# A change to a kernel

A Trainium2 kernel in raw Bass. Each change is traced through the code before it is run; then its result is given, and at the end why.

## The inputs

The reference program's inputs, by name, type and shape:

~~~text
L0_attn_x: float32 [8, 512, 128]
L0_attn_Wq: float32 [128, 128]
L0_attn_bq: float32 [128]
L0_attn_Wk: float32 [128, 128]
L0_attn_bk: float32 [128]
L0_attn_Wv: float32 [128, 128]
L0_attn_bv: float32 [128]
L0_attn_Wo: float32 [128, 128]
L0_attn_bo: float32 [128]
L0_ffn_W1: float32 [8, 128, 512]
L0_ffn_b1: float32 [8, 512]
L0_ffn_W2: float32 [8, 512, 128]
L0_ffn_b2: float32 [8, 128]
L0_ffn_Wr: float32 [128, 8]
L0_ffn_br: float32 [8]
L1_attn_Wq: float32 [128, 128]
L1_attn_Wk: float32 [128, 128]
L1_attn_Wv: float32 [128, 128]
L1_attn_Wo: float32 [128, 128]
L1_ffn_router_w: float32 [16, 128]
L1_ffn_router_b: float32 [16]
L1_ffn_w1: float32 [16, 128, 512]
L1_ffn_b1: float32 [16, 512]
L1_ffn_w2: float32 [16, 512, 128]
L1_ffn_b2: float32 [16, 128]
~~~

## The kernel

This version passes the check below. Parts that the changes do not touch are left out, as marked.

~~~python
from contextlib import ExitStack
import concourse.bass as bass
import numpy as np
from concourse import mybir
ALU = mybir.AluOpType
ACT = mybir.ActivationFunctionType
F32 = mybir.dt.float32
BF16 = mybir.dt.bfloat16
I32 = mybir.dt.int32
U32 = mybir.dt.uint32
AX_X = mybir.AxisListType.X
P = 128
D = 128
BATCHES, SEQ = 8, 512
TOKENS = BATCHES * SEQ
NT = TOKENS // P
GT = SEQ // P
# ... lines 18 to 23 left out
CAPACITY = -(-5 * TOKENS * 2 // (4 * 16))
E0, S0 = 8, 2
E1, S1 = 16, CAPACITY // P
MOE = [dict(E=E0, S=S0, tiles=TOKENS * 2 // (S0 * P) + E0 - 1), dict(E=E1, S=S1, tiles=E1)]
assert CAPACITY == S1 * P
SLOTS = max(m["tiles"] * m["S"] * P for m in MOE)
PAIRS = 2 * TOKENS
REGION = TOKENS + S0 * P
# ... lines 32 to 42 stand in the diff
WROW = FC * P + FC * D + FC + D
FFN0, ATTN, FFN1, LINATTN = range(4)
SUBLAYERS = [FFN0, ATTN, FFN0, FFN1, LINATTN, FFN1]
# ... lines 46 to 56 left out
EARLY = 8
LATE = 16
# ... lines 59 to 64 stand in the diff
    for name, n in [("ident", P), ("before", P), ("ones", P), ("tokid", NT), ("eoff", E1),
                    ("region", E1), ("tile", MOE[0]["tiles"]),
                    ("of_expert", E0), ("tile_at", 2), ("looked_up", 2),
                    ("trash", SLOTS // P), ("blockmask", D), ("headmask", HEADS),
                    ("rope_c", SEQ), ("rope_s", SEQ)]:
# ... lines 70 to 72 left out
def constants():
# ... lines 74 to 85 left out
    put("tile", np.arange(MOE[0]["tiles"]))
    put("of_expert", (p % E0)[:, None] == np.arange(E0)[None, :])
    put("tile_at", (p // E0)[:, None] * (S0 * P) + np.array([S0 * P - 1, 0])[None, :])
    put("looked_up", np.stack([(p % E0) * (REGION // (S0 * P)) + p // E0 - SPARE_ROW, p % E0], 1))
    put("trash", PAIRS + np.arange(SLOTS // P)[None, :] * P + p[:, None])
# ... lines 91 to 93 left out
    ang = (np.arange(SEQ, dtype=np.float32)[:, None] * inv[None, :]).astype(np.float32).astype(np.float64)
# ... lines 95 to 99 left out
WEIGHTS = [("r0", E0), ("rb0", GT * E0), ("wq", D), ("wqr", D), ("wk", D), ("wkr", D), ("wv", D), ("wo", D),
           ("lq", D), ("lkv", 2 * D), ("lo", D), ("r1", E1),
           ("bq", 1), ("bqr", 1), ("bk", 1), ("bkr", 1), ("bv", D), ("bo", D),
# ... lines 103 to 109 left out
def build(nc, x_in, cst_in, w_in, ex0_in, ex1_in, out):
# ... lines 111 to 114 left out
    with ctx:
        def sb(name, shape, dt=F32):
            return ctx.enter_context(nc.sbuf_tensor(name, shape, dt))
        def sem(name):
            return ctx.enter_context(nc.semaphore(name))
        X = sb("X", [P, NT, D])
# ... lines 121 to 128 left out
        XT = sb("XT", [P, 2, SEQ])
        PS = ctx.enter_context(nc.psum_tensor("PS", [P, 8 * 512], F32))
        def bank(n, a=0, b=512):
            return PS[:, 512 * n + a:512 * n + b]
# ... lines 133 to 141 left out
        class Carver:
            def __init__(self):
                self.at = 0
            def __call__(self, shape, dt=F32, rows=P):
# ... lines 146 to 149 left out
                v = arena[0:rows, self.at:self.at + n]
# ... lines 151 to 158 left out
        cv = Carver()
# ... lines 160 to 164 left out
        SUM = cv([2, E1], BF16)
        SUMF = cv([E1])
        R1 = cv([20, NT])
        SLOT = cv([2, NT], U32)
# ... lines 169 to 175 stand in the diff
        RKB = cv([2, GT * E0])
        shared = cv.at
        XR = cv([2, NT, ROW])
        WE = cv([RING, WROW])
# ... lines 180 to 188 stand in the diff
        YF = cv([2, NT, D])
        cv = Carver()
        cv.at = shared
        QS = cv([QK_RING, 4, SEQ], BF16)
        KS = cv([QK_RING, 4, SEQ], BF16)
        QH = cv([HI_RING, 2, SEQ], BF16)
        KH = cv([HI_RING, 2, SEQ], BF16)
        PT = cv([2, 4, GT, SEQ])
# ... lines 197 to 201 left out
        OT = cv([SEQ])
        RD = cv([GT, 4])
        AO = cv([GT, D])
        AT = cv([SEQ])
        QF = cv([2, SEQ])
        QT = cv([2, SEQ])
        QR = cv([2, SEQ])
        QP = cv([PARTS, 2, SEQ], BF16)
        cv = Carver()
        cv.at = behind
        LQM = cv([2, SEQ])
        LQE = cv([2, SEQ])
        LQF = cv([2, SEQ])
# ... lines 215 to 222 left out
        LAT = cv([2, SEQ])
        ZERO = sb("ZERO", [P, S0, ROW])
        ones_bf = sb("ones_bf", [P, P], BF16)
        before_bf = sb("before_bf", [P, P], BF16)
        LOOK = sb("LOOK", [P, 2, P], BF16)
        BUFS = [nc.dram_tensor("dispatched0", (E0 * REGION + SPARE, ROW), F32).ap(),
# ... lines 229 to 235 stand in the diff
        s_xs, s_tr, s_xt = sem("xs_ready"), sem("xs_transposed"), sem("xt_ready")
        s_row = sem("rows_copied")
        s_batch = [sem(f"batch_dispatched{u}") for u in range(2)]
# ... lines 239 to 243 left out
        s_counts, s_tiles, s_tails = sem("counts_done"), sem("tiles_ready"), sem("tails_cleared")
        s_slot, s_disp = sem("slots_ready"), sem("rows_dispatched")
        s_early, s_sum0 = sem("early_rows_dispatched"), sem("early_choices_summed")
        s_counts0, s_tiles0 = sem("early_counts_done"), sem("full_tiles_ready")
        s_xp = [sem(f"tile_rows_in{r}") for r in range(RING)]
        s_we = [sem(f"expert_in{r}") for r in range(RING)]
# ... lines 250 to 256 stand in the diff
        s_yl, s_ys = [sem(f"last_y_loaded{c}") for c in range(NG // 2)], sem("last_y_scaled")
# ... lines 258 to 270 left out
        s_va, s_fill = sem("v_copied"), sem("stack_filled")
# ... lines 272 to 292 left out
        def ffn_of(L):
            return sum(k in (FFN0, FFN1) for k in SUBLAYERS[:L])
        FFNS = [k for k in SUBLAYERS if k in (FFN0, FFN1)]
        def moe_of(f):
            return MOE[0 if FFNS[f] == FFN0 else 1]
        def first_kind(f):
            return sum(k == FFN0 for k in FFNS[:f])
        TILES0 = [sum(moe_of(j)["tiles"] for j in range(f)) for f in range(len(FFNS) + 1)]
        def rounds(f, r):
# ... lines 302 to 309 stand in the diff
            n = chunks_held(S)
            at = 2048 // n * (q % n)
            return PS[:, at:at + S * P]
        def fused(L):
            return L == 0 or SUBLAYERS[L - 1] in (FFN0, FFN1) and SUBLAYERS[L] in FUSED
        def under_attention(L):
            return L > 0 and SUBLAYERS[L - 1] == ATTN
        def hidden_route(L):
            return L > 0 and SUBLAYERS[L - 1] in (ATTN, LINATTN)
        def rows0(L):
            return NG * sum(k in (ATTN, LINATTN) for k in SUBLAYERS[:L])
        def routed_before(L):
# ... lines 322 to 328 stand in the diff
            def __init__(self, eng, s):
# ... lines 330 to 339 left out
        @block.sync
# ... lines 341 to 347 stand in the diff
                    sp.dma_start(WT[:, 0:ROUTER], w_in[:, 0:ROUTER]).then_inc(s_wr, 16)
# ... lines 349 to 351 left out
            for a in range(E0 * REGION, E0 * REGION + SPARE, S0 * P):
                sp.dma_start(BUFS[0][a:a + S0 * P, :].rearrange("(p r) c -> p r c", p=P),
                             ZERO[:, :, :]).then_inc(s_spare, 16)
            def fetch(L, i, u):
                f = ffn_of(L)
                src = YK[0:PAIRS, :].rearrange("(k t p) c -> p k t c", k=2, p=P)
                if not (isinstance(i, int) and i == 0):
                    sp.wait_ge(s_comb, i * 2 + (f * NG + u - 1))
                for k in range(2):
                    sp.dma_start(YC[:, u, k], src[:, k, bass.ds(i * (2 * GT) + u * GT, GT), :])\
# ... lines 362 to 369 left out
            def store_keys(b, n):
                sp.dma_start(QKD[b, 1, PARTS * n:PARTS * n + PARTS].rearrange("a r t -> r a t"),
                             QP[:, n, 1, :].unsqueeze(1).to_broadcast((P, PARTS, SEQ))).then_inc(s_qd, 16)
# ... lines 373 to 379 left out
            def moe(L):
# ... lines 381 to 383 left out
                m, T0 = moe_of(f), TILES0[ffn_of(L)]
                S, tiles, ex = m["S"], m["tiles"], ex_in[SUBLAYERS[L] == FFN1]
                buf = BUFS[0 if S == S0 else 1]
                def where(tau):
                    if S == S0:
                        row = sp.value_load(TS[0:1, bass.ds(tau, 1)], min_val=0, max_val=E0 * REGION + SPARE - S0 * P)
                        e = sp.value_load(ET[0:1, bass.ds(tau, 1)], min_val=0, max_val=E0 - 1)
                        return row, e
                    return tau * REGION, tau
                def rows_in(r, row):
                    sp.dma_start(XP[:, r, 0:S, :], buf[bass.ds(row, S * P), :]
                                 .rearrange("(j p) c -> p j c", p=P)).then_inc(s_xp[r], 16)
                def expert_in(r, e):
                    sp.dma_start(WE[:, r, :], ex[bass.ds(e, 1)].rearrange("o p n -> p (o n)"))\
                      .then_inc(s_we[r], 16)
                def clear_tail(e):
                    end = sp.value_load(CNT[0:1, e:e + 1], min_val=e * REGION, max_val=e * REGION + TOKENS)
                    sp.dma_start(buf[bass.ds(end, S0 * P), :].rearrange("(p r) c -> p r c", p=P),
                                 ZERO[:, :, :]).then_inc(s_tails, 16)
                if S == S0:
                    sp.wait_ge(s_tiles0, first_kind(f) + 1)
                if under_attention(L):
                    sp.wait_ge(s_od, NG)
                if S == S1:
# ... lines 408 to 431 stand in the diff
                    sp.wait_ge(s_yc, T0 + tau - (RING - 1))
# ... lines 433 to 440 stand in the diff
                    rows_in(r, row)
                    if S == S0:
                        expert_in(r, e)
                whole = tiles // RING - 1
# ... lines 445 to 447 left out
                for c in range(RING * (whole + 1), tiles):
# ... lines 449 to 455 stand in the diff
                        fetch(L, 0, 0)
# ... lines 457 to 459 left out
            def attention(L):
# ... lines 461 to 465 left out
                def load(G):
                    b, g, r, z = G // 4, G % 4, G % QK_RING, G % HI_RING
                    q, k = [QKD[b, w].rearrange("a (d h) t -> (a d) (h t)", h=HEADS) for w in range(2)]
                    own = slice(4 * g * SEQ, 4 * (g + 1) * SEQ)
                    upper = slice((4 * g + 2) * SEQ, 4 * (g + 1) * SEQ)
# ... lines 471 to 484 left out
                def clear(e):
                    sp.dma_start(BUFS[1][e * REGION:e * REGION + CAPACITY, :].rearrange("(p r) c -> p r c", p=P),
                                 ZERO[:, 0:1, :].to_broadcast((P, S1, ROW))).then_inc(s_cleared, 16)
                sp.wait_ge(s_fill, FILLS)
# ... lines 489 to 502 left out
            for L, kind in enumerate(SUBLAYERS):
                if kind in (FFN0, FFN1):
                    moe(L)
                elif kind == ATTN:
# ... lines 507 to 509 left out
            L = len(SUBLAYERS) - 1
            res = out.rearrange("(t p) d -> p t d", p=P)
            src = YK[0:PAIRS, :].rearrange("(k t p) c -> p k t c", k=2, p=P)
            for c in range(NG // 2):
                cols = slice(c * 2 * GT, (c + 1) * 2 * GT)
                sp.dma_start(YF[:, 0, cols], src[:, 0, cols, :]).then_inc(s_yl[c], 16)
            for b in range(NG):
                cols = slice(b * GT, b * GT + GT)
                sp.wait_ge(s_comb, NG * ffn_of(L) + b + 1)
                sp.dma_start(res[:, cols, :], X[:, cols, :]).then_inc(s_out, 16)
            sp.wait_ge(s_out, 16 * NG)
        @block.gpsimd
        def _(pool):
            nc.gpsimd.memset(ZERO[:, :, :], 0.0).then_inc(s_zero, 1)
            chain = Chain(pool, s_pool_chain)
            def moe(L):
                f = ffn_of(L)
                m, T0 = moe_of(f), TILES0[ffn_of(L)]
                S, tiles = m["S"], m["tiles"]
                buf = BUFS[0 if S == S0 else 1]
                if S == S1:
                    pool.wait_ge(s_cleared, CLEARED)
                for t in range(0 if hidden_route(L) else NT):
                    if t % GT == 0:
                        pool.wait_ge(s_row, NG * f + t // GT + 1)
                        pool.wait_ge(s_slot, NG * f + t // GT + 1)
# ... lines 536 to 569 stand in the diff
                        scatter(i, c)
                for c in range(RING * whole, tiles):
                    scatter(0, c)
            def linear(L):
# ... lines 574 to 584 left out
                def dispatch(r, half):
                    pool.wait_ge(s_row, NG * f + r + 1)
                    pool.wait_ge(s_slot, NG * f + r + 1)
                    for j in range(2 * half, 2 * half + 2):
                        t = r * GT + j
                        for k in range(2):
                            pool.indirect_dma_start(BUFS[1], bass.IndirectOffsetOnAxis(ap=SLOT[:, k, t:t + 1], axis=0),
# ... lines 592 to 601 left out
            def attention(L):
                def deviations(b):
                    cols = slice(b * GT, b * GT + GT)
# ... lines 605 to 613 left out
                pool.wait_ge(s_fill, FILLS)
# ... lines 615 to 652 left out
            def route_tags(L, r):
                f, u, cols = ffn_of(L), r % 2, slice(r * GT, r * GT + GT)
                if r >= 2:
                    pool.wait_ge(s_batch[u], 16 * 2 * GT * (r // 2))
# ... lines 657 to 659 left out
            def route_rows(L, r):
                f, u, t0 = ffn_of(L), r % 2, r * GT
                cols = slice(t0, t0 + GT)
                rows = XRB[:, u]
# ... lines 664 to 666 left out
                for j in range(GT):
                    ins = pool.tensor_scalar(rows[:, 0, j, 0:D], X[:, t0 + j, :], MEAN[:, t0 + j:t0 + j + 1],
# ... lines 669 to 671 left out
                pool.tensor_copy(rows[:, 1, :, 0:D], rows[:, 0, :, 0:D]).then_inc(s_row, 1)
# ... lines 673 to 675 left out
            def route_slots(L, r):
                f, u, E = ffn_of(L), r % 2, E0
                cols = slice(r * GT, r * GT + GT)
# ... lines 679 to 683 left out
                chain(pool.tensor_tensor(half[:, 0:2], m_[:, 0:2], m_[:, 2:4], ALU.add))
                chain(pool.tensor_tensor(SUMF[:, 0:E], half[:, 0], half[:, 1], ALU.add))
# ... lines 686 to 692 stand in the diff
                    chain(more)
                pool.wait_ge(s_rk, r + 1)
# ... lines 695 to 702 left out
            def send_rows(L, r, lo, hi):
# ... lines 704 to 706 left out
                for i in range(lo, hi):
                    k, t = i % 2, r * GT + i // 2
                    pool.indirect_dma_start(BUFS[0], bass.IndirectOffsetOnAxis(ap=SLOT[:, k, t:t + 1], axis=0),
                                            XRB[:, u, k, i // 2, :], None).then_inc(s_batch[u], 16)
            for L, kind in enumerate(SUBLAYERS):
                if kind in (FFN0, FFN1):
                    moe(L)
                elif kind == ATTN:
# ... lines 715 to 718 left out
        def _(act):
            def route(L):
                f, z = ffn_of(L), routed_before(L)
                def root(b):
                    cols = slice(b * GT, b * GT + GT)
                    act.wait_ge(s_fv, z + b + 1)
                    act.activation(LN[:, 7, cols], LN[:, 6, cols], ACT.Sqrt).then_inc(s_fd, 1)
                def centre(b):
                    for j in range(GT):
                        t = b * GT + j
                        ins = act.activation(XR[:, 0, t, 0:D], X[:, t, :], ACT.Identity, bias=LN[:, 8, t:t + 1])
# ... lines 730 to 737 left out
                def rows(b):
# ... lines 739 to 755 left out
            def moe(L):
                f = ffn_of(L)
                m, T0 = moe_of(f), TILES0[ffn_of(L)]
                S, tiles = m["S"], m["tiles"]
# ... lines 760 to 791 left out
            def attention(L):
# ... lines 793 to 813 left out
                def last_rows():
                    rows = XRB[:, (NG - 1) % 2]
                    act.wait_ge(s_xs2, NG)
                    act.activation(rows[:, 1, :, 0:D], rows[:, 0, :, 0:D], ACT.Copy).then_inc(s_row, 1)
                def exp(G, j, k):
# ... lines 819 to 821 left out
                    act.activation(PT[:, G % 2, j, k, :], bank(4 + k % 2),
                                   ACT.Exp, scale=float(1.0 / np.sqrt(HD))).then_inc(s_exp, 1)
# ... lines 824 to 945 left out
                        front_scale(i + 2)
# ... lines 947 to 953 stand in the diff
                    act.dma_start(YF[:, 1, cols], src[:, 1, cols, :]).then_inc(s_yl[c], 16)
# ... lines 955 to 959 left out
            for L, kind in enumerate(SUBLAYERS):
                if kind in (FFN0, FFN1):
                    moe(L)
                elif kind == ATTN:
# ... lines 964 to 966 left out
            second_experts(len(SUBLAYERS) - 1)
        @block.tensor
        def _(pe):
# ... lines 970 to 973 left out
            def tile_lookup(q, n, tiles):
                pe.wait_ge(s_tab, 2 * q + 2)
                pe.matmul(bank(n, 32, 32 + tiles), LOOK[:, 0, :], PICK[:, 0:tiles], start=True, stop=True)
                pe.matmul(bank(n, 96, 96 + tiles), LOOK[:, 1, :], PICK[:, 0:tiles], start=True, stop=True)\
                  .then_inc(s_place, 1)
# ... lines 979 to 991 left out
            def route(L):
                f, z = ffn_of(L), routed_before(L)
                E = moe_of(f)["E"]
                wr = wt("r0" if SUBLAYERS[L] == FFN0 else "r1")
# ... lines 996 to 1011 left out
                def ranks(b):
# ... lines 1013 to 1016 left out
                    for j in range(GT - 1):
                        pe.matmul(bank(4 + u, E * (j + 1), E * GT).rearrange("p (a b) -> p a b", b=E), ones_bf[:, :],
                                  m_[:, E * j:E * j + E].unsqueeze(1).to_broadcast((P, GT - 1 - j, E)),
                                  start=False, stop=False)
                    pe.matmul(bank(4 + u, 0, GT * E).rearrange("p (a b) -> p a b", b=E), ones_bf[:, :],
                              SUM[:, u, 0:E].unsqueeze(1).to_broadcast((P, GT, E)), start=False, stop=True)\
# ... lines 1023 to 1029 left out
                logits(1)
                for b in range(1, NG):
# ... lines 1032 to 1043 stand in the diff
                    pe.wait_ge(s_wt, 16)
            def moe(L):
                f = ffn_of(L)
                m, T0 = moe_of(f), TILES0[ffn_of(L)]
                E, S, tiles = m["E"], m["S"], m["tiles"]
# ... lines 1049 to 1051 left out
                if S == S0:
                    pe.wait_ge(s_tiles0, first_kind(f) + 1)
# ... lines 1054 to 1056 left out
                def final_counts():
                    pe.wait_ge(s_sum, first_kind(f) + 1)
                    if under_attention(L):
                        pe.wait_ge(s_rk, NG)
                    pe.matmul(bank(7, 0, E), ones_bf[:, :], SUM[:, 0, 0:E], start=True, stop=True).then_inc(s_counts, 1)
                def turn(i, c):
                    tau, r = i * RING + c, c % RING
                    pe.wait_ge(s_xp[r], i * 16 + 16 * (rounds0(f, r) + c // RING + 1))
                    if not (isinstance(i, int) and i == 0 and c == 0):
# ... lines 1066 to 1069 left out
                def hidden(i, c):
# ... lines 1071 to 1073 left out
                    for q in range(FC):
                        if not (isinstance(i, int) and i == 0 and c == 0 and q < chunks_held(S)):
# ... lines 1076 to 1081 left out
                    if L == 0 and tau == FIRST_DONE + 6:
                        turn_first()
                    if L == 0 and tau == FIRST_DONE + 7:
                        project_first(0)
                    if L == 0 and tau == FIRST_DONE + 8:
                        project_first(1)
                def outputs(i, c):
                    tau, r = i * RING + c, c % RING
                    pe.wait_ge(s_g, tau * FC + (T0 * FC + FC))
                    if not (isinstance(i, int) and i == 0 and c == 0):
                        pe.wait_ge(s_yc, T0 + tau)
                    for s in range(S):
                        for q in range(FC):
                            mm = pe.matmul(PS[:, 3072 + P * s:3072 + P * s + P], HT[:, c % PAIR, q, P * s:P * s + P],
                                           WE[:, r, DFF + q * D:DFF + q * D + D], start=(q == 0), stop=(q == FC - 1))
                    mm.then_inc(s_y, 1)
                    if S == S0 and tau == 1:
                        final_counts()
# ... lines 1100 to 1106 stand in the diff
                whole = (tiles - 2) // RING
                def steps(i):
                    for c in range(1, RING + 1):
                        turn(i, c + 1)
                        hidden(i, c)
                        outputs(i, c - 1)
                steps(0)
                for i in range(1, whole):
                    steps(i)
                for c in range(RING * whole + 1, tiles + 1):
                    if c + 1 < tiles:
                        turn(0, c + 1)
                    if c < tiles:
                        hidden(0, c)
                    outputs(0, c - 1)
            def attention(L):
# ... lines 1123 to 1199 left out
                def route_ranks(r, n=7):
# ... lines 1201 to 1203 left out
                    for a in range(GT - 1):
                        pe.matmul(bank(n, E0 * (a + 1), E0 * GT).rearrange("p (a b) -> p a b", b=E0), ones_bf[:, :],
                                  m_[:, E0 * a:E0 * a + E0].unsqueeze(1).to_broadcast((P, GT - 1 - a, E0)),
                                  start=False, stop=False)
                    pe.matmul(bank(n, 0, GT * E0).rearrange("p (a b) -> p a b", b=E0), ones_bf[:, :],
                              SUM[:, r % 2, 0:E0].unsqueeze(1).to_broadcast((P, GT, E0)), start=False, stop=True)\
                      .then_inc(s_rank, 1)
                def step(G, j, read):
# ... lines 1212 to 1225 left out
                    if j == 0 and G == GROUPS + 1:
# ... lines 1227 to 1238 stand in the diff
                        pe.wait_ge(*read)
# ... lines 1240 to 1402 left out
        def _(dve):
            chain = Chain(dve, s_dve)
            def group_stats(t0):
                for j in range(GT):
                    ins = dve.bn_stats(BST[:, bass.ds(t0 + j, 1), :].rearrange("p a b -> p (a b)"),
                                       X[:, bass.ds(t0 + j, 1), :].rearrange("p a b -> p (a b)"))
                return ins
            def combine_last(L):
                f = ffn_of(L)
                for b in range(NG):
                    dve.wait_ge(s_yl[b // 2], 32)
                    for t in range(b * GT, b * GT + GT):
                        ins = dve.scalar_tensor_tensor(out=X[:, t, :], in0=YF[:, 0, t, :], scalar=GATE[:, 0, t:t + 1],
                                                       in1=X[:, t, :], op0=ALU.mult, op1=ALU.add)
                    chain(ins)
                    dve.wait_ge(s_ys, b + 1)
                    xb = X[:, b * GT:b * GT + GT, :]
                    dve.tensor_tensor(xb, xb, YF[:, 1, b * GT:b * GT + GT, :], ALU.add).then_inc(s_comb, 1)
            def normalise(L, i, u, *waits):
                for s, n in waits:
                    dve.wait_ge(s, n)
                for j in range(GT):
                    t = i * (2 * GT) + (GT * u + j)
                    ins = dve.tensor_scalar(XS[:, u, j, :], X[:, bass.ds(t, 1), :].rearrange("p a b -> p (a b)"),
                                            MEAN[:, bass.ds(t, 1)], RSTD[:, bass.ds(t, 1)],
                                            ALU.subtract, ALU.mult)
                ins.then_inc(s_xs, 1)
            def tile_marks(n, upper):
                chain(dve.tensor_tensor(RE[:, 3, :], bank(n, 0, E0), cst("of_expert"), ALU.mult))
                chain(dve.tensor_reduce(RE[:, 4, 0:1], RE[:, 3, :], AX_X, ALU.add))
                chain(dve.tensor_tensor(RE[:, 5, 0:1], RE[:, 4, 0:1], cst("tile_at")[:, upper:upper + 1], ALU.is_gt))
            def tile_picks(n, q, tiles):
                dve.tensor_scalar(PICK[:, 0:tiles], cst("tile")[:, 0:tiles], bank(n, 16, 17), RE[:, 5, 0:1],
                                  ALU.is_equal, ALU.mult).then_inc(s_tab, 1)
            def tile_rows(n, q, T, done):
                k = T.stop - T.start
                dve.wait_ge(s_place, 2 * q + 2)
                chain(dve.tensor_scalar(ET[:, T], bank(n, 96, 96 + k), float(E0 - 1), None, ALU.min))
# ... lines 1441 to 1455 stand in the diff
                combining = L > 0 and SUBLAYERS[L - 1] in (FFN0, FFN1)
                def gather(b, k):
# ... lines 1458 to 1462 left out
                    for j in range(GT):
                        t = b * GT + j
                        ins = dve.scalar_tensor_tensor(out=X[:, t, :], in0=YC[:, b % 2, k, j, :],
                                                       scalar=GATE[:, k, t:t + 1], in1=X[:, t, :],
# ... lines 1467 to 1472 left out
                def moments(b):
# ... lines 1474 to 1480 stand in the diff
                    dve.tensor_scalar(a[6], a[9], LN_EPS, None, ALU.add).then_inc(s_fv, 1)
# ... lines 1482 to 1492 left out
                rb = wt("rb0" if SUBLAYERS[L] == FFN0 else "rb1").rearrange("p (a b) -> p a b", a=GT)
                eoff = cst("eoff")[:, 0:E].unsqueeze(1).to_broadcast((P, GT, E))
                region = cst("region")[:, 0:E].unsqueeze(1).to_broadcast((P, GT, E))
                def choose(b):
                    u, n, cols = b % 2, NG * f + b + 1, slice(b * GT, b * GT + GT)
# ... lines 1498 to 1515 left out
                    dve.tensor_tensor(m_, oh[0], oh[1], ALU.add).then_inc(s_mask, 1)
# ... lines 1517 to 1523 stand in the diff
                        more.then_inc(s_sum, 1)
                    else:
                        chain(more)
                def place(b):
                    u, cols = b % 2, slice(b * GT, b * GT + GT)
# ... lines 1529 to 1535 left out
                def tags():
# ... lines 1537 to 1540 left out
                    chain(dve.memset(SUM[:, 0], 0.0))
# ... lines 1542 to 1547 left out
                if L == 0:
                    dve.wait_ge(s_cst, 16)
                    dve.tensor_copy(before_bf[:, :], cst("before"))
                    chain(dve.tensor_copy(ones_bf[:, :], cst("ones")))
# ... lines 1552 to 1560 left out
                for b in range(NG):
# ... lines 1562 to 1565 left out
                        newton(1)
# ... lines 1567 to 1573 stand in the diff
                    if b + 2 < NG:
# ... lines 1575 to 1579 left out
            def combine_front(L, b, k):
# ... lines 1581 to 1583 left out
                for j in range(GT):
                    t = b * GT + j
                    ins = dve.scalar_tensor_tensor(out=X[:, t, :], in0=YC[:, b % 2, k, j, :],
                                                   scalar=GATE[:, k, t:t + 1], in1=X[:, t, :],
# ... lines 1588 to 1605 left out
            def rope(b, n):
# ... lines 1607 to 1611 left out
                to, bias, turn = ((QF, "bq", "rope_c"), (QT, "bqr", "rope_s"), (QF, "bk", "rope_c"), (QT, "bkr", "rope_s"))[n]
# ... lines 1613 to 1615 left out
            def moe(L):
                f = ffn_of(L)
                m, T0 = moe_of(f), TILES0[ffn_of(L)]
                E, S, tiles = m["E"], m["S"], m["tiles"]
# ... lines 1620 to 1624 left out
                def rest_of_tiles(part):
                    q = 2 * first_kind(f) + 1
                    if part == 0:
                        dve.wait_ge(s_counts, first_kind(f) + 1)
                        chain(dve.tensor_tensor(CNT[:, :], bank(7, 0, E), cst("region")[:, 0:E], ALU.add))
                        tile_marks(7, 1)
                        chain(dve.tensor_tensor(RE[:, 5, 0:1], RE[:, 5, 0:1], RE[:, 6, 0:1], ALU.subtract))
# ... lines 1632 to 1640 stand in the diff
                    chain(dve.reciprocal(r[7], r[6]))
                    chain(dve.tensor_tensor(r[8], r[5], r[7], ALU.mult))
# ... lines 1643 to 1646 left out
                if E == E1:
                    softmax_gates()
                    for k in range(2):
                        chain(dve.tensor_scalar(r[13], r[2 + k], 64.0, float(REGION), ALU.add, ALU.mult))
                        chain(dve.tensor_tensor(r[14], r[9 + k], r[13], ALU.subtract))
                        chain(dve.tensor_scalar(r[11 + k], r[14], float(CAPACITY), None, ALU.is_lt))
# ... lines 1653 to 1659 left out
                def tile_in(i, c):
                    tau = i * RING + c
                    dve.wait_ge(s_xpt, T0 + tau + 1)
                    if not (isinstance(i, int) and i == 0 and c < PAIR):
                        dve.wait_ge(s_h, (tau - (PAIR - 1)) * FC + T0 * FC)
# ... lines 1665 to 1672 stand in the diff
                    dve.tensor_scalar(a[0], idf, tag, None, ALU.is_ge).then_inc(s_dve, 1)
                    steps.n += 1
# ... lines 1675 to 1683 stand in the diff
                        rest_of_tiles(0)
                    if E == E0 and tau == 4:
# ... lines 1686 to 1692 left out
                    if L == 0 and tau == FIRST_DONE + 2:
                        combine_front(L + 1, 0, 0)
                        combine_front(L + 1, 0, 1)
                    if L == 0 and tau == FIRST_DONE + 4:
                        norm_front(L + 1, 0)
                    if L == 0 and tau == FIRST_DONE + 6:
                        rope(0, 0)
                        rope(0, 1)
                    if L == 0 and tau == FIRST_DONE + 7:
                        rope(0, 2)
                        rope(0, 3)
                    if L == 0 and tau == FIRST_DONE + 8:
# ... lines 1705 to 1708 left out
                whole = (tiles - 2) // RING
# ... lines 1710 to 1716 left out
                for c in range(RING * whole + 1, tiles + 1):
                    if c + 1 < tiles:
                        tile_in(0, c + 1)
                    tile_out(0, c - 1, chain)
                if L == len(SUBLAYERS) - 1:
                    combine_last(L)
            def attention(L):
# ... lines 1724 to 1767 left out
                def last_rows():
# ... lines 1769 to 1779 left out
                    dve.wait_ge(s_batch[u], 16 * 2 * GT * (b // 2))
# ... lines 1781 to 2045 left out
~~~

## The check

Each version is built for the chip and then run in the instruction-level simulator with its race detector on. The run must end, and the outputs must be finite and agree with the reference within bounds. A version can fail by a data race, a semaphore race, a deadlock, NaN or inf, wrong values, a read of memory that it has not written, or a refusal by the build. The simulator fills memory that was never written with NaN and refuses most reads of bytes that still belong to an earlier tile.

## Change 1, to the kernel above

~~~diff
--- before.py
+++ after.py
@@ -32,11 +32,12 @@
 SPARE = S0 * P
 SPARE_ROW = E0 * REGION // (S0 * P)
 assert E0 * (TOKENS // (S0 * P)) == P and REGION % (S0 * P) == 0 and SPARE_ROW <= 256
-EARLY_BATCHES = 6
-FULL = -(-(2 * EARLY_BATCHES * SEQ - E0 * (S0 * P - 1)) // (S0 * P))
-REST = MOE[0]["tiles"] - FULL
-FIRST_DONE = FULL + 2 * E0 - 4
+EARLY_BATCHES = (5, 6)
+FULL = tuple(-(-(2 * n * SEQ - E0 * (S0 * P - 1)) // (S0 * P)) for n in EARLY_BATCHES)
+REST = tuple(MOE[0]["tiles"] - n for n in FULL)
+FIRST_DONE = FULL[0] + 2 * E0 - 4
 FILLS = 8
+FIRST_FILL = 22
 ROW = D + 1
 TAG = 65536.0
 NEG = -3.0e38
@@ -59,6 +60,7 @@
 XCHUNKS = NG
 ROUTER = E0 + GT * E0
 RING = 4
+OUT_RING = 8
 PAIR = 2
 def constant_layout():
     at, out = 0, {}
@@ -169,7 +171,7 @@
         RE = cv([8, E0])
         ET = cv([MOE[0]["tiles"]], I32)
         MARK = cv([2], BF16)
-        PICK = cv([REST], BF16)
+        PICK = cv([max(REST) + max(REST) % 2], BF16)
         TS = cv([MOE[0]["tiles"]], I32)
         CNT = cv([E0], I32)
         XRB = cv([2, 2, GT, ROW])
@@ -180,9 +182,9 @@
         XP = cv([RING, S1, ROW])
         XPT = cv([PAIR, S1 * P])
         HT = cv([PAIR, FC, S1 * P])
-        YS = cv([RING, S1, D])
+        YS = cv([RING * S1, D])
         IDF = cv([RING, 3, S1])
-        ID = cv([RING, S1], U32)
+        ID = cv([RING * S1], U32)
         behind = cv.at
         cv = Carver()
         cv.at = shared
@@ -229,7 +231,7 @@
                 nc.dram_tensor("dispatched1", (E1 * REGION, ROW), F32).ap()]
         YK = nc.dram_tensor("expert_out", (PAIRS + SLOTS, D), F32).ap()
         QKD = nc.dram_tensor("qk_products", (BATCHES, 2, PRODUCTS, P, SEQ), BF16).ap()
-        s_x = [sem(f"x_loaded{c}") for c in range(XCHUNKS)]
+        s_x = [sem(f"x_loaded{c}") for c in range(2 + (XCHUNKS - 2) // 2)]
         s_cst, s_wt = sem("cst_loaded"), sem("weights_loaded")
         s_zero, s_cleared, s_spare = sem("zeros_made"), sem("scratch_cleared"), sem("spare_tiles_cleared")
         s_dve, s_pool_chain = sem("dve_step"), sem("pool_step")
@@ -250,7 +252,7 @@
         s_xpt, s_xpc = sem("tile_transposed"), sem("tile_copied")
         s_h, s_g = sem("hidden_done"), sem("gelu_done")
         s_y, s_yc = sem("y_done"), sem("y_copied")
-        s_yo = [sem(f"y_scattered{r}") for r in range(RING)]
+        s_yo = [sem(f"y_scattered{r}") for r in range(OUT_RING)]
         s_yin = [sem(f"y_gathered{u}") for u in range(2)]
         s_comb = sem("group_combined")
         s_out = sem("out_stored")
@@ -302,8 +304,11 @@
             return len(range(r, moe_of(f)["tiles"], RING))
         def rounds0(f, r):
             return sum(rounds(j, r) for j in range(f))
+        def out_ring(S):
+            return OUT_RING if S == S0 else RING
         def scattered0(f, r):
-            return sum(rounds(j, r) * moe_of(j)["S"] * 16 for j in range(f))
+            return sum(len(range(r, moe_of(j)["tiles"], out_ring(moe_of(j)["S"]))) * moe_of(j)["S"] * 16
+                       for j in range(f) if r < out_ring(moe_of(j)["S"]))
         def chunks_held(S):
             return 4 if S * P <= 512 else 2
         def hidden_chunk(S, q):
@@ -322,7 +327,7 @@
             return NG * sum(k in (FFN0, FFN1) and not hidden_route(j) for j, k in enumerate(SUBLAYERS[:L]))
         def dispatched(L):
             return 16 * 2 * NT * sum(k in (FFN0, FFN1) and not under_attention(j)
-                                     for j, k in enumerate(SUBLAYERS[:L + 1])) - 16 * 2 * GT * EARLY_BATCHES
+                                     for j, k in enumerate(SUBLAYERS[:L + 1])) - 16 * 2 * GT * EARLY_BATCHES[0]
         def batch(n):
             return 0 <= n < NG
         class Chain:
@@ -341,7 +346,8 @@
         def _(sp):
             xs, n = x_in.rearrange("(t p) d -> p t d", p=P), NT // XCHUNKS
             for c in range(XCHUNKS):
-                sp.dma_start(X[:, n * c:n * c + n, :], xs[:, n * c:n * c + n, :]).then_inc(s_x[c], 16)
+                sp.dma_start(X[:, n * c:n * c + n, :], xs[:, n * c:n * c + n, :])\
+                  .then_inc(s_x[c if c < 2 else 1 + c // 2], 16)
                 if c == 0:
                     rope = CL["rope_c"][0]
                     sp.dma_start(CST[:, 0:rope], cst_in[:, 0:rope]).then_inc(s_cst, 16)
@@ -408,24 +414,25 @@
                     for r in range(RING):
                         expert_in(r, r)
                 if f == 0:
-                    sp.wait_ge(s_early, 16 * 2 * GT * EARLY_BATCHES)
+                    sp.wait_ge(s_early, 16 * 2 * GT * EARLY_BATCHES[0])
                 elif under_attention(L):
                     for u in range(2):
-                        sp.wait_ge(s_batch[u], 16 * 2 * GT * (EARLY_BATCHES // 2))
+                        sp.wait_ge(s_batch[u], 16 * 2 * GT * (EARLY_BATCHES[1] // 2))
                 else:
                     sp.wait_ge(s_disp, dispatched(L))
+                full = FULL[first_kind(f)] if S == S0 else None
                 def load(i, c):
                     tau, r = i * RING + c, c % RING
-                    if S == S0 and tau == FULL - E0:
+                    if S == S0 and tau == full - E0:
                         sp.wait_ge(s_tiles, first_kind(f) + 1)
-                    if S == S0 and FULL - E0 <= tau < FULL:
-                        clear_tail(tau - (FULL - E0))
-                    if S == S0 and tau == FULL:
+                    if S == S0 and full - E0 <= tau < full:
+                        clear_tail(tau - (full - E0))
+                    if S == S0 and tau == full:
                         sp.wait_ge(s_tails, 16 * E0 * (first_kind(f) + 1))
-                    if f == 0 and tau == FULL:
+                    if f == 0 and tau == full:
                         sp.wait_ge(s_spare, 16 * (SPARE // (S0 * P)))
                         sp.wait_ge(s_disp, dispatched(L))
-                    if under_attention(L) and tau == FULL:
+                    if under_attention(L) and tau == full:
                         for u in range(2):
                             sp.wait_ge(s_batch[u], 16 * 2 * GT * (NG // 2))
                     row, e = where(tau)
@@ -433,8 +440,8 @@
                     rows_in(r, row)
                     expert_in(r, e)
                     if L == 0 and tau == FIRST_DONE + RING:
-                        for k in range(RING):
-                            sp.wait_ge(s_yo[k], 16 * S * len(range(k, FIRST_DONE, RING)))
+                        for k in range(OUT_RING):
+                            sp.wait_ge(s_yo[k], 16 * S * len(range(k, FIRST_DONE, OUT_RING)))
                         fetch(L, 0, 0)
                 for r in range(RING):
                     row, e = where(r)
@@ -449,7 +456,7 @@
                     load(0, c)
                 if L == 0:
                     store_first()
-                for r in range(RING):
+                for r in range(OUT_RING):
                     sp.wait_ge(s_yo[r], scattered0(f + 1, r))
                 if L + 1 < len(SUBLAYERS):
                     if L > 0:
@@ -536,34 +543,37 @@
                     for k in range(2):
                         sent = pool.indirect_dma_start(buf, bass.IndirectOffsetOnAxis(ap=SLOT[:, k, t:t + 1], axis=0),
                                                        XR[:, k, t, :], None)
-                        if L == 0 and t < GT * EARLY_BATCHES:
+                        if L == 0 and t < GT * EARLY_BATCHES[0]:
                             sent.then_inc(s_early, 16)
                         else:
                             sent.then_inc(s_disp, 16)
                 def fill(n):
                     if n == 0:
                         pool.wait_ge(s_zero, 1)
-                        pool.wait_ge(s_early, 16 * 2 * GT * EARLY_BATCHES)
+                        pool.wait_ge(s_early, 16 * 2 * GT * EARLY_BATCHES[0])
                         pool.wait_ge(s_disp, dispatched(L))
                     if n < QK_RING:
                         pool.memset(QS[64:STACK, n], 0.0).then_inc(s_fill, 1)
                     else:
                         pool.memset(KS[64:STACK, n - QK_RING], 1.0).then_inc(s_fill, 1)
+                def fills_done(tau):
+                    return min(max(0, (tau - FIRST_FILL + 1) // 2), FILLS)
                 def scatter(i, c):
-                    tau, r = i * RING + c, c % RING
+                    tau = i * RING + c
+                    r = tau % out_ring(S)
                     pool.wait_ge(s_yc, T0 + tau + 1)
                     pool.nop(nofuse=True)
-                    for s in range(S):
-                        pool.indirect_dma_start(YK, bass.IndirectOffsetOnAxis(ap=ID[:, r, s:s + 1], axis=0),
-                                                YS[:, r, s, :], None).then_inc(s_yo[r], 16)
+                    for s in range(S * r, S * r + S):
+                        pool.indirect_dma_start(YK, bass.IndirectOffsetOnAxis(ap=ID[:, s:s + 1], axis=0),
+                                                YS[:, s, :], None).then_inc(s_yo[r], 16)
                     if L == 0 and tau == FIRST_DONE + 2:
                         pool.wait_ge(s_st1, 1)
-                        pool.wait_ge(s_fill, (tau - FULL - RING) // 2)
+                        pool.wait_ge(s_fill, fills_done(tau))
                         chain(pool.memset(LN[:, 7, :], -0.5))
                         deviation(slice(0, GT)).then_inc(s_rs1, 1)
                         pool.wait_ge(s_rs1, 1)
-                    if f == 0 and tau >= FULL + RING and (tau - FULL) % 2 == 0 and (tau - FULL - RING) // 2 < FILLS:
-                        fill((tau - FULL - RING) // 2)
+                    if f == 0 and fills_done(tau + 1) > fills_done(tau):
+                        fill(fills_done(tau))
                 whole = tiles // RING
                 for i in range(0, whole):
                     for c in range(RING):
@@ -686,7 +696,7 @@
                 more = pool.tensor_tensor(SUM[:, 1 - u, 0:E], SUM[:, u, 0:E], SUMF[:, 0:E], ALU.add)
                 if r == NG - 1:
                     more.then_inc(s_sum, 1)
-                elif r == EARLY_BATCHES - 1:
+                elif r == EARLY_BATCHES[1] - 1:
                     more.then_inc(s_sum0, 1)
                     pool.wait_ge(s_sum0, 2)
                 else:
@@ -947,7 +957,7 @@
             def second_experts(L):
                 f = ffn_of(L)
                 src = YK[0:PAIRS, :].rearrange("(k t p) c -> p k t c", k=2, p=P)
-                for r in range(RING):
+                for r in range(OUT_RING):
                     act.wait_ge(s_yo[r], scattered0(f + 1, r))
                 for c in range(NG // 2):
                     cols = slice(c * 2 * GT, (c + 1) * 2 * GT)
@@ -1032,12 +1042,12 @@
                     if b + 1 < NG:
                         turn_rows(b + 1)
                     ranks(b)
-                    if L == 0 and b == EARLY_BATCHES - 1:
+                    if L == 0 and b == EARLY_BATCHES[0] - 1:
                         pe.wait_ge(s_sum0, 1)
-                        pe.matmul(bank(6, 0, E), ones_bf[:, :], SUM[:, EARLY_BATCHES % 2, 0:E], start=True, stop=True)\
+                        pe.matmul(bank(6, 0, E), ones_bf[:, :], SUM[:, EARLY_BATCHES[0] % 2, 0:E], start=True, stop=True)\
                           .then_inc(s_counts0, 1)
                         tile_places(0, 6)
-                        tile_lookup(0, 6, FULL)
+                        tile_lookup(0, 6, FULL[0])
                     if b + 1 < NG:
                         logits(b + 1)
                 if L == 0:
@@ -1100,7 +1110,7 @@
                     if S == S0 and tau == 3:
                         tile_places(2 * first_kind(f) + 1, 7)
                     if S == S0 and tau == 5:
-                        tile_lookup(2 * first_kind(f) + 1, 7, REST)
+                        tile_lookup(2 * first_kind(f) + 1, 7, REST[first_kind(f)])
                 turn(0, 0)
                 turn(0, 1)
                 hidden(0, 0)
@@ -1227,12 +1237,12 @@
                         route_ranks(NG - 2, 2)
                     if j == 1 and G == GROUPS + 1:
                         pe.wait_ge(s_sum0, 2)
-                        pe.matmul(bank(3, 0, E0), ones_bf[:, :], SUM[:, EARLY_BATCHES % 2, 0:E0], start=True, stop=True)\
+                        pe.matmul(bank(3, 0, E0), ones_bf[:, :], SUM[:, EARLY_BATCHES[1] % 2, 0:E0], start=True, stop=True)\
                           .then_inc(s_counts0, 1)
                     if j == 2 and G == GROUPS + 1:
                         tile_places(2, 3)
                     if j == 3 and G == GROUPS + 1:
-                        tile_lookup(2, 3, FULL)
+                        tile_lookup(2, 3, FULL[1])
                     if has_e:
                         scores(G, j, 2)
                     if j == 1 and g == 0 and batch(b + 1):
@@ -1441,15 +1451,15 @@
                 dve.tensor_scalar(TS[:, T], bank(n, 32, 32 + k), float(SPARE_ROW), float(S0 * P), ALU.add, ALU.mult)\
                    .then_inc(done, 1)
             def full_tiles(n, bk):
-                q = 2 * n - 2
+                q, full = 2 * n - 2, FULL[n - 1]
                 dve.wait_ge(s_counts0, n)
                 tile_marks(bk, 0)
                 dve.tensor_copy(MARK[:, 0:2], RE[:, 5, 0:1].to_broadcast((P, 2))).then_inc(s_tab, 1)
                 dve.wait_ge(s_place, 2 * q + 1)
-                chain(dve.tensor_scalar(RE[:, 7, 0:1], bank(bk, 16, 17), float(FULL), None, ALU.is_lt))
+                chain(dve.tensor_scalar(RE[:, 7, 0:1], bank(bk, 16, 17), float(full), None, ALU.is_lt))
                 chain(dve.tensor_tensor(RE[:, 6, 0:1], RE[:, 7, 0:1], RE[:, 5, 0:1], ALU.mult))
-                tile_picks(bk, q, FULL)
-                tile_rows(bk, q, slice(0, FULL), s_tiles0)
+                tile_picks(bk, q, full)
+                tile_rows(bk, q, slice(0, full), s_tiles0)
             def route(L):
                 f, z = ffn_of(L), routed_before(L)
                 E = moe_of(f)["E"]
@@ -1474,7 +1484,7 @@
                     t0 = b * GT
                     a = [LN[:, k, t0:t0 + GT] for k in range(12)]
                     if L == 0:
-                        dve.wait_ge(s_x[b], 16)
+                        dve.wait_ge(s_x[b if b < 2 else 1 + b // 2], 16 if b < 2 else 32)
                     chain(group_stats(t0))
                     chain.many(*[dve.bn_aggr(LN[:, 0:10:9, t], BST[:, t, :]) for t in range(t0, t0 + GT)])
                     dve.tensor_scalar(a[8], a[0], -1.0, None, ALU.mult)
@@ -1517,7 +1527,7 @@
                     dve.wait_ge(s_mask, n)
                     chain(dve.tensor_reduce(SUMF[:, 0:E], m_.rearrange("p a b -> p b a"), AX_X, ALU.add))
                     more = dve.tensor_tensor(SUM[:, 1 - u, 0:E], SUM[:, u, 0:E], SUMF[:, 0:E], ALU.add)
-                    if L == 0 and b == EARLY_BATCHES - 1:
+                    if L == 0 and b == EARLY_BATCHES[0] - 1:
                         more.then_inc(s_sum0, 1)
                         dve.wait_ge(s_sum0, 1)
                     elif L == 0 and b == NG - 1:
@@ -1567,7 +1577,7 @@
                     elif b + 2 < NG:
                         gather(b + 2, 0)
                     place(b)
-                    if L == 0 and b == EARLY_BATCHES - 1:
+                    if L == 0 and b == EARLY_BATCHES[0] - 1:
                         full_tiles(1, 6)
                     if b == 0:
                         gather(2, 0)
@@ -1632,9 +1642,9 @@
                         dve.tensor_copy(MARK[:, 0:2], RE[:, 5, 0:1].to_broadcast((P, 2))).then_inc(s_tab, 1)
                     if part == 1:
                         dve.wait_ge(s_place, 2 * q + 1)
-                        tile_picks(7, q, REST)
+                        tile_picks(7, q, REST[first_kind(f)])
                     if part == 2:
-                        tile_rows(7, q, slice(FULL, FULL + REST), s_tiles)
+                        tile_rows(7, q, slice(FULL[first_kind(f)], tiles), s_tiles)
                 def softmax_gates():
                     dve.wait_ge(s_ex, f + 1)
                     chain(dve.tensor_scalar(r[6], r[5], 1.0, None, ALU.add))
@@ -1665,8 +1675,10 @@
                     dve.tensor_copy(XPT[:, c % PAIR, 0:S * P], PS[:, 2048:2048 + S * P]).then_inc(s_xpc, 1)
                 def tile_out(i, c, steps):
                     tau, r_ = i * RING + c, c % RING
-                    if not (isinstance(i, int) and i == 0 and c < RING):
-                        dve.wait_ge(s_yo[r_], i * (16 * S) + 16 * S * (c // RING) + scattered0(f, r_))
+                    o = tau % out_ring(S)
+                    rows = slice(S * o, S * o + S)
+                    if tau >= out_ring(S):
+                        dve.wait_ge(s_yo[o], 16 * S * (tau // out_ring(S)) + scattered0(f, o))
                     idf = XP[:, r_, 0:S, D]
                     trash = cst("trash")[:, bass.ds(tau * S, S)]
                     a = [IDF[:, r_, k, 0:S] for k in range(3)]
@@ -1675,9 +1687,9 @@
                     steps(dve.scalar_tensor_tensor(out=a[1], in0=idf, scalar=tag, in1=trash,
                                                    op0=ALU.subtract, op1=ALU.subtract))
                     steps(dve.tensor_tensor(a[2], a[0], a[1], ALU.mult))
-                    steps(dve.tensor_tensor(ID[:, r_, 0:S], a[2], trash, ALU.add))
+                    steps(dve.tensor_tensor(ID[:, rows], a[2], trash, ALU.add))
                     dve.wait_ge(s_y, T0 + tau + 1)
-                    dve.tensor_tensor(YS[:, r_, 0:S, :], PS[:, 3072:3072 + S * P].rearrange("p (a b) -> p a b", a=S),
+                    dve.tensor_tensor(YS[:, rows, :], PS[:, 3072:3072 + S * P].rearrange("p (a b) -> p a b", a=S),
                                       WE[:, r_, WROW - D:WROW].unsqueeze(1).to_broadcast((P, S, D)), ALU.add)\
                        .then_inc(s_yc, 1)
                     if E == E0 and tau == 2:
~~~

### Trace

1. Hunks in order.
- Constants: `EARLY_BATCHES`, `FULL` and `REST` become tuples; `FIRST_DONE` uses `FULL[0]`; `FIRST_FILL = 22` and `OUT_RING = 8` are new.
- Buffers: `PICK` takes the larger REST, while `YS` and `ID` are flattened.
- Semaphores: `s_x` shrinks by pairing chunks, and `s_yo` grows to 8. `out_ring` and `scattered0` follow, as does `dispatched`.
- SP: x loads, early waits, `full` in `load`, the `s_yo` waits.
- Pool: `s_early`, `fill` timing, scatter slots, `s_sum0`.
- ACT: the `s_yo` wait.
- PE: early counts, `tile_lookup` widths (banks 6, 7, 3).
- DVE: `full_tiles`, the `s_x` wait, `s_sum0`, `tile_rows` slices, `tile_out` slots.

2. Numbers. `S0*P` = 256 and `MOE[0]["tiles"]` = 8192/256 + 7 = 39. For 5 batches: 5120 − 8·255 = 3080, and 3080/256 rounds up to 13. For 6: 4104/256 rounds up to 17. So FULL = (13, 17), REST = (26, 22) and FIRST_DONE = 13 + 16 − 4 = 25. The former values were 17, 22 and 29.

3. Capacity. S1 = 640/128 = 5, so `YS` keeps 20 rows of D. Eight slots of S0 = 2 use rows 0 to 15, and four slots of 5 use 0 to 19. `ID[:, rows]` follows the same slice in DVE and Pool. `PICK` is 26 wide; lookup results sit in bank columns 32..58 and 96..122, which do not overlap. This closes.

4. X loads. With XCHUNKS = NG = 8, `s_x` has 5 entries. Chunks 2 and 3 go to index 2, chunks 4 and 5 to 3, chunks 6 and 7 to 4. The DVE wait `1 + b // 2` with 32 asks for both chunks in full, so an intermediate count from two DMAs cannot satisfy it. Closed by `16 if b < 2 else 32`.

5. Output ring. Does `16 * S * (tau // out_ring(S)) + scattered0(f, o)` match the increments? In FFN0, tau = 8 on slot 0 waits for 32: two scatters of 16 by tau = 0. At tau = 38, slot 6 has seen 6, 14, 22 and 30, and 4·32 = 128 is awaited. In FFN1 tau = 15 uses slot 3 after three tiles of 80, which is 240 plus the base. The base sums the same ranges, and slots 4 to 7 gain nothing in FFN1. At `FIRST_DONE + RING` = 29, `s_yo[0]` is awaited at 128 (tau 0, 8, 16, 24); the next writer, tau 32, itself waits for 128, so no later increment can stand in. Closed.

6. FIRST_DONE as a guarantee. `tile_at` orders candidates level by level over the 8 experts; batch 0 occupies at most levels 0 and 1, 16 tiles. Thirteen full tiles with at most 10 per expert include at least 4 of those 16, so 25 tiles suffice if that order holds. The code of `tile_places` is left out; the bound itself agrees with the constant.

7. Sum parity. `b == 4` has u = 0 and writes `SUM[:, 1]`; the PE reads `SUM[:, 5 % 2]`, which is index 1. The Pool path has r = 5 writing index 0 and PE reading `6 % 2` = 0. Closed.

8. Fills. `fills_done(22)` = 0 and `fills_done(23)` = 1, so fill 0 comes at tau 22 and fill 7 at 36, before the last tile 38. At tau 27 the awaited count is 3, with fills issued at 22, 24 and 26. Closed.

9. SP `load` for f = 0. `if S == S0 and tau == full - E0: sp.wait_ge(s_tiles, first_kind(f) + 1)` now stands at tau = 13 − 8 = 5; it stood at 9. What raises `s_tiles` to 1, and does that need tile 5? The printed source is `tile_rows(7, q, slice(FULL[first_kind(f)], tiles), s_tiles)`, part 2 of `rest_of_tiles`; `full_tiles` raises `s_tiles0` instead. With q = 1, `tile_rows` first waits for `s_place` at 2q + 2 = 4.

10. Who raises `s_place` to 4? The early lookup closes at 2. The remaining pair are `tile_places(2 * first_kind(f) + 1, 7)` and `tile_lookup(...)`, issued by PE inside `outputs` at `tau == 3` and `tau == 5`. The diff leaves these indices alone. Part 1 on DVE also waits for `s_place` at 2q + 1 = 3, which needs the first of them.

11. PE by hand. The order is turn 0, turn 1, hidden 0, then `steps(0)`:
- c = 1: turn 2, hidden 1, outputs 0.
- c = 2: turn 3, hidden 2, outputs 1, `final_counts`.
- c = 3: turn 4, hidden 3, outputs 2.
- c = 4: turn 5 precedes hidden 4 and outputs 3.

Turn 5 has r = 1 and waits `s_xp[1]` at 16·(0 + 5//4 + 1) = 32. Tile 1 gave 16; the second 16 comes from `rows_in(r, row)` of tile 5, which follows the `s_tiles` wait in the same `load`.

12. Can anything break the ring? SP holds at tile 5 for `s_tiles`; `s_tiles` needs `s_place` = 4; that needs PE outputs 3 and 5; outputs 3 stands behind turn 5; turn 5 needs SP's tile 5. The SP sequencer runs its own stream in order, and the DMA page of the Trainium skill puts a semaphore wait on the issuing sequencer before dispatch, so tile 5 cannot be issued past it. The SP loop header is left out, but the loads before it cover tiles 0 to 3 only and the tail covers c from RING·(whole+1) = 36, so tile 5 falls in between through `load`. All printed increments of `s_xp` are in `rows_in`.

13. The former numbers test this. With 17, the wait stood at tile 9. PE reached turn 9 only at c = 8, after outputs 5 at c = 6, so lookup, part 2 and `s_tiles` came first. With 13, the wait arrives four tiles earlier while the lookup schedule stays. The second FFN0 keeps full = 17 and its wait at 9, so only f = 0 is caught.

14. Remaining places. `dispatched` subtracts 5 batches exactly as Pool sends `t < GT * 5` to `s_early`. The `s_batch` wait uses `EARLY_BATCHES[1] // 2` = 3. Both agree.

15. Weighing. The output ring, parity, fills and widths close. The cycle of steps 9 to 12 depends on no data or timing, is met in the first sublayer, and precedes any output. The forecast is that the run stops with SP waiting for `s_tiles`, PE waiting for `s_xp[1]` and DVE waiting behind them.

Verdict before the run: it deadlocks (chance of passing: 4 in 100).

### Result

The version deadlocked.

~~~text
DeadlockException: Deadlock detected!
simulate(): machine quiescent with 5 timeline(s) still parked — deadlock:
  Core 0: PE waits for SP, SP waits for DVE, DVE waits for PE.
  Core 0: PE is stuck at I-9240 (EventSemaphore, just before kernel.py:1078): tile_rows_in1 (Sem137) is 16 and must be >= 32. SP I-247 (DMACopy, kernel.py:400) would add 16, but comes 12 instructions after I-211, where SP is stuck; 26 more instructions would add to it.
  Core 0: SP is stuck at I-211 (TensorLoad, kernel.py:406): tiles_ready (Sem128) is 0 and must be >= 1. DVE I-16769 (TensorScalarPtr, kernel.py:1451) would add 1, but comes 26 instructions after I-16729, where DVE is stuck; 1 more instruction would add to it.
  Core 0: DVE is stuck at I-16729 (EventSemaphore, just before kernel.py:1675): tile_transposed (Sem144) is 5 and must be >= 6. PE I-9242 (Matmult, kernel.py:1078) would add 1, but comes 2 instructions after I-9240, where PE is stuck; 104 more instructions would add to it.
  Core 0: PL is stuck at I-3374 (EventSemaphore, just before kernel.py:567): y_copied (Sem149) is 3 and must be >= 4. DVE I-16739 (TensorTensor, kernel.py:1692) would add 1, but comes 7 instructions after I-16729, where DVE is stuck; 106 more instructions would add to it.
  Core 0: ACT is stuck at I-6169 (EventSemaphore, just before kernel.py:781): hidden_done (Sem146) is 16 and must be >= 17. PE I-9246 (Matmult, kernel.py:1089) would add 1, but comes 4 instructions after I-9240, where PE is stuck; 423 more instructions would add to it.
~~~

## Trying a fix

Steps 9 to 12 found this fault: the message has SP parked on `tiles_ready` 0 of 1, PE on `tile_rows_in1` 16 of 32 and DVE on `tile_transposed` 5 of 6. `full - E0` made 5 of 9. This repair restores tile 9 and must still clear eight tails before tile 13.

~~~diff
--- before.py
+++ after.py
@@ -424,8 +424,9 @@
                 def load(i, c):
                     tau, r = i * RING + c, c % RING
-                    if S == S0 and tau == full - E0:
+                    if S == S0 and tau == full - E0 // 2:
                         sp.wait_ge(s_tiles, first_kind(f) + 1)
-                    if S == S0 and full - E0 <= tau < full:
-                        clear_tail(tau - (full - E0))
+                    if S == S0 and full - E0 // 2 <= tau < full:
+                        for e in range(2 * (tau - (full - E0 // 2)), 2 * (tau - (full - E0 // 2)) + 2):
+                            clear_tail(e)
                     if S == S0 and tau == full:
                         sp.wait_ge(s_tails, 16 * E0 * (first_kind(f) + 1))
~~~

For f = 0 the wait returns to tile 9, so tiles 5 to 8 are loaded and PE and DVE can pass the lookup. Tiles 9 to 12 clear two tails each, which gives the 8 · 16 = 128 awaited at tile 13. The second FFN0 moves from 9 to 13, still before 17. Each tail starts at a final count, beyond every dispatched row. The chief risk is a later fault in the 25-tile bound or the fills, which the first run never reached. Chance of passing: 86 in 100.

The patched version passed the check.

The pass confirms that with the first wait back at tile 9 the cycle is gone and no second fault shows on this input; the patched version was not run on a chip. The patch cures the fault. The tails go out over four tiles instead of eight, also in the second FFN0, where tile 9 had worked. The line that says at which tile DVE runs part 2 of `rest_of_tiles` is left out; that it is reached before tile 9 is needed rests on the pass, not on the printed code. Another place for a repair, not tried, is the lookup schedule, at `tau == 3` and `tau == 5` on PE with its DVE parts.

## Why change 1 failed

An instruction stream cannot pass its own blocked wait, so every producer of the awaited signal must be able to issue from what was loaded before it. This follows from the code; the Trainium skill's DMA page puts the wait on the issuing sequencer before dispatch. In the original kernel 17 − 8 = 9 protected the line, since PE passes outputs 5 before turn 9. A chip would hang too (not run).

The trace in hindsight. The forecast was right, and steps 9 to 12 decided it. Step 12 left open the SP loop header, which is left out; the message settles it, since the rows DMA I-247 stands after I-211 in SP's stream. Step 6 rested on the left-out `tile_places`; the deadlock does not test it. The patched version, with the same `FIRST_DONE`, passed in the simulator, which agrees with the bound on this input without proving it. The trace named no second fault, and none appeared.

To carry over. When a wait in a load loop moves earlier, or the work that raises its signal moves later, recount whether the signal's producers can still issue from the tiles loaded before that wait, taking each engine's own instruction order into account.
